# A change to a kernel

A Trainium2 kernel in raw Bass. Each change is traced through the code before it is run; then its result is given, and at the end why.

## The inputs

From the reference program:

~~~python
kernel_name = 'mk_decoder_preln_d2_seqx_r8_7fb845'
~~~

The reference program's inputs, by name, type and shape:

~~~text
x: float32 [64, 64, 256]
ctx_2048: float32 [64, 64, 256]
L0_attn_mu_r: float32 [256]
L0_attn_mu_k: float32 [256]
L0_attn_mu_v: float32 [256]
L0_attn_wkv_w: float32 [256]
L0_attn_wkv_u: float32 [256]
L0_attn_Wr: float32 [256, 256]
L0_attn_Wk: float32 [256, 256]
L0_attn_Wv: float32 [256, 256]
L0_attn_Wo: float32 [256, 256]
L0_xattn_w_in: float32 [192, 64]
L0_xattn_b_in: float32 [192]
L0_xattn_w_out: float32 [64, 64]
L0_xattn_b_out: float32 [64]
L0_xattn_w_ct: float32 [64, 64]
L0_xattn_b_ct: float32 [64]
L0_ffn_w_gate_up: float32 [2048, 256]
L0_ffn_w_proj: float32 [256, 1024]
L1_attn_Wq: float32 [256, 256]
L1_attn_bq: float32 [256]
L1_attn_Wk: float32 [256, 256]
L1_attn_bk: float32 [256]
L1_attn_Wv: float32 [256, 256]
L1_attn_bv: float32 [256]
L1_attn_Wo: float32 [256, 256]
L1_attn_bo: float32 [256]
L1_ffn_Wr: float32 [256, 8]
L1_ffn_Wg: float32 [8, 256, 256]
L1_ffn_Wu: float32 [8, 256, 256]
L1_ffn_Wd: float32 [8, 256, 256]
~~~

## The kernel

This version passes the check below. Parts that the changes do not touch are left out, as marked.

~~~python
from contextlib import ExitStack
import numpy as np
import concourse.bass as bass
from concourse import mybir
F32 = mybir.dt.float32
BF16 = mybir.dt.bfloat16
ALU = mybir.AluOpType
ACT = mybir.ActivationFunctionType
AX = mybir.AxisListType
P = 128
SEQS, T, D = 64, 64, 256
PAIRS = SEQS * T // P
NT = D // P
S2 = P // T
HW = 8
HD = T // HW
# ... lines 17 to 65 left out
    for to in range(P):
# ... lines 67 to 80 left out
def wait(eng, sem, value):
    if isinstance(value, int) and value <= 0:
        return
    eng.wait_ge(sem, value)
# ... lines 85 to 114 left out
def normalise(nc, v, core, out, p, width=1):
    last = None
    for w in range(width):
        last = nc.vector.tensor_scalar(out[:, w, :] if width > 1 else out,
                                       core.x[:, p + w, :], core.stat[:, p + w, 0:1],
                                       core.stat[:, p + w, 1:2], ALU.subtract, ALU.mult)
# ... lines 121 to 123 left out
        self.core = core
# ... lines 125 to 139 left out
def load_x(core, x_dram, const_dram, first, others, zeros, tiles):
    nc = core.nc
    parts, each = 4, PAIRS // 4
    with ExitStack() as ctx:
# ... lines 144 to 154 left out
        with nc.Block() as block:
# ... lines 156 to 193 left out
            def _(g):
# ... lines 195 to 199 left out
                nc.gpsimd.tensor_tensor(var[:], core.stat[:, :, 1], core.eps.broadcast_to([P, PAIRS]),
                                        ALU.add).then_inc(rstd, 1)
                g.wait_ge(rstd, 1)
                nc.gpsimd.tensor_tensor(core.stat[:, :, 1], var[:], core.mhalf.broadcast_to([P, PAIRS]),
                                        ALU.pow).then_inc(rstd, 1)
def wide_attention(core, name, ctx_dram, w=None, later=None):
    nc, c, ps = core.nc, core.c, core.ps
    banded = w is not None
    NHS = S2 * HW
    width = WIN if banded else D
    RING = 2
    LEAD = 3
    QUAD = 4
    QUADS = NHS // QUAD
    COLS = P // QUAD
    BANK_T, BANK_O, BANK_N, BANK_PREP, BANK_END = 2, 4, 5, 6, 7
    TURNS = 2 * QUADS
    ALIGNED = 4
    SUM_ROW = 2 * HD
    TURN = 0, 2, 1, 3
# ... lines 220 to 228 left out
    with ExitStack() as ctx:
# ... lines 230 to 238 left out
        parts = sb("parts", [P, 2, PARTS, D], BF16)
        rest = sb("rest", [P, 2, D])
        scratch = [core.nc.dram_tensor(f"{name}_rows{u}", (2, P, ROWS, D), BF16).ap() for u in range(2)]
        qp = [[sb(f"qp{u}{s}", [P, HW, D], BF16) for s in range(S2)] for u in range(2)]
        kp = [[sb(f"kp{u}{s}", [P, HW, D], BF16) for s in range(S2)] for u in range(2)]
        mx = [sb(f"mx{s}", [P, MX]) for s in range(S2)]
        mrest = sb("mrest", [P, MX])
        mparts = sb("mparts", [P, P], BF16)
        mrow = [sb(f"mrow{s}", [PARTS * MX, P], BF16) for s in range(S2)]
        ident16 = sb("ident16", [P, P], BF16)
        vs = [sb(f"vs{u}", [P, NHS, NT, COLS]) for u in range(2)]
        pr = [sb(f"pr{r}", [P, NT, D]) for r in range(2 * QUAD)]
        o_sb = sb("o", [P, 2, D])
        o_rows = core.nc.dram_tensor(f"{name}_o_rows", (P, 2 * D), F32).ap()
        inv_rows = core.nc.dram_tensor(f"{name}_inv_rows", (NHS, D), F32).ap()
        sums = sb("sums", [P, NHS * D // P])
        inv = sb("inv", [P, NHS * D // P])
        rden = sb("rden", [P, D])
        on = sb("on", [P, D])
        if banded:
            band16 = sb("band16", [P, NT, WIN], BF16)
            masked = sb("masked", [P, NT, WIN], BF16)
            tick = sb("tick", [P, 1])
            gate = sb("gate", [P, D])
            y = sb("y", [P, D])
        fin = Finish(core, name, ctx)
        landed = [sem(f"ctx_landed{u}") for u in range(2)]
        stored = [sem(f"stored{u}") for u in range(2)]
        placed, rows_in = per_buffer("placed"), per_buffer("rows_in")
        preset, k_preset = sem("preset"), sem("k_preset")
        normed, projected, qk_ready, v_made, vo_ready = (sem(n) for n in ("normed", "projected", "qk", "v_made", "vo"))
        rounded, left_over = sem("rounded"), sem("left_over")
        scores, maxed, max_parts, max_turned, max_kept = (sem(n) for n in ("scores", "maxed", "max_parts", "max_turned", "max_kept"))
        scores_t, exped, multiplied, o_kept, aligned, normal = (sem(n) for n in ("scores_t", "exped", "multiplied", "o_kept", "aligned", "normal"))
        o_stored, sums_in, inverted, inv_stored, inv_in = (sem(n) for n in ("o_stored", "sums_in", "inverted", "inv_stored", "inv_in"))
        gated_mm, gated, out_mm = (sem(n) for n in ("gated_mm", "gated", "out_mm"))
        def idx(p, j):
            return nth(p, NHS, j)
        def run(p, s):
            return nth(p, S2, s)
        def there(p):
            return not (isinstance(p, int) and p >= PAIRS)
        def masked_by_product(h):
            return h % 4 == 3
        def next_head(p, u, j):
            return (p, u, j) if j < NHS else (p + 1, 1 - u, j - NHS)
        with nc.Block() as block:
            @block.sync
            def _(sp):
                def load_context(p, u):
                    if banded:
                        wait(sp, gated, 2 * (p - 1))
                        to = enc[u][:]
                    else:
                        wait(sp, v_made, p - 1)
                        to = qk[u][:, 1, :]
                    sp.dma_start(to, ctx_dram.rearrange("(n s) t d -> n (s t) d", s=S2)[p]).then_inc(landed[u], 16)
                def store(p, u):
                    sp.wait_ge(left_over, 2 * (p + 1))
                    for s in range(S2):
                        if p >= 2:
                            sp.wait_ge(placed[u][s], by_parity(p - 2, u, 64))
                    at = 0
                    for part, n in Q_ROWS:
                        src = parts[:, 0, part, :].rearrange("p (a d) -> p a d", a=1).broadcast_to([P, n, D])
                        sp.dma_start(scratch[u][0, :, at:at + n, :], src).then_inc(stored[u], 16)
                        at += n
                    at = 0
                    for n in K_ROWS:
                        sp.dma_start(scratch[u][1, :, at:at + n, :], parts[:, 1, 0:n, :]).then_inc(stored[u], 16)
                        at += n
                def place(p, u, s):
                    if s == 0:
                        sp.wait_ge(stored[u], by_parity(p, u, 96))
                    wait(sp, scores_t, idx(p - 2, HW * (s + 1)))
                    for m, to in enumerate((qp, kp)):
                        for a in range(QUADS // 2):
                            src = scratch[u][m].rearrange("(g h d) r x -> h (d r) g x", g=QUAD, h=QUADS)[TURN[s * QUADS // 2 + a]]
                            sp.dma_start(to[u][s][0:ROWS * HD, a * QUAD:(a + 1) * QUAD, :], src).then_inc(placed[u][s], 16)
                def place_maxima(p, u, s):
# ... lines 319 to 357 stand in the diff
                        load_context(p, u)
                load_context(0, 0)
                if not banded:
                    load_context(1, 1)
                sp.wait_ge(preset, 1)
                for p in range(2):
                    sp.wait_ge(k_preset, p + 1)
                    store(p, p)
                    for s in range(S2):
                        place(p, p, s)
                if not banded:
# ... lines 369 to 378 stand in the diff
                    s, h = divmod(j, HW)
                    if h == 0:
                        pe.wait_ge(placed[u][s], by_parity(p, u, 64))
                    wait(pe, maxed, idx(p, j) - len(SCORES) + 1)
                    for mt in range(NT):
                        lo = mt * BAND if banded else 0
                        out = ps[:, SCORES[idx(p, j) % len(SCORES)], mt * D:mt * D + width]
                        by_product = banded and masked_by_product(h)
                        mm = nc.tensor.matmul(out, qp[u][s][0:R_MAX, h, mt * P:(mt + 1) * P],
                                              kp[u][s][0:R_MAX, h, lo:lo + width], start=True, stop=not by_product)
                        if by_product:
                            mm = nc.tensor.matmul(out, ident16[:], band16[:, mt, :], start=False, stop=True)
                    mm.then_inc(scores, 1)
                def make_scores_t(p, u, j):
                    s, h = divmod(j, HW)
                    if h == 0:
                        pe.wait_ge(rows_in[u][s], by_parity(p, u, 16))
                    wait(pe, exped, idx(p, j) - RING + 1)
                    for nt in range(NT):
                        lo = nt * BAND if banded else 0
                        out = ps[:, BANK_T + j % RING, nt * D:nt * D + width]
                        mm = nc.tensor.matmul(out, kp[u][s][:, h, nt * P:(nt + 1) * P], qp[u][s][:, h, lo:lo + width],
                                              start=True, stop=not banded)
                        if banded:
                            mm = nc.tensor.matmul(out, ident16[:], band16[:, nt, :], start=False, stop=True)
                    mm.then_inc(scores_t, 1)
                def multiply(p, u, part):
                    t, nt = divmod(part, NT)
                    if nt == 0:
                        pe.wait_ge(exped, idx(p, QUAD * (t + 1)))
                    if part == 0:
                        pe.wait_ge(vo_ready, p + 1)
                        wait(pe, o_kept, p)
                    first = t % 2 == 0 and nt == 0
                    q = slice(0, D) if first or not banded else slice(nt * BAND, nt * BAND + WIN)
                    for g in range(QUAD):
                        out = ps[g * COLS:(g + 1) * COLS, BANK_O, t // 2 * D + q.start:t // 2 * D + q.stop]
                        mm = nc.tensor.matmul(out, vs[u][:, QUAD * g + TURN[t], nt, :], pr[(QUAD * t + g) % (2 * QUAD)][:, nt, q],
                                              start=first, stop=(t % 2 == 1 and nt == NT - 1), tile_position=(0, g * COLS))
                    mm.then_inc(multiplied, 1)
                def align(p):
                    pe.wait_ge(o_kept, p + 1)
                    wait(pe, normal, p)
                    for half in range(2):
                        at = C_SELECT + half * P
                        mm = nc.tensor.matmul(ps[:, BANK_N, 0:D], c[:, at:at + P], o_sb[:, half, :],
                                              start=(half == 0), stop=(half == 1))
                    mm.then_inc(aligned, 1)
                def project(p, u):
                    pe.wait_ge(normed, p + 1)
                    wait(pe, qk_ready, p)
                    wait(pe, max_kept, run(p - 2, 0) + 1)
                    nc.tensor.matmul(ps[:, BANK_PREP, 0:D], w["q"], xn[u][:], start=True, stop=True)
                    nc.tensor.matmul(ps[:, BANK_PREP, D:2 * D], w["k"], xn[u][:], start=True, stop=True).then_inc(projected, 1)
                def make_values(p, u):
                    wait(pe, max_kept, run(p, 0))
                    if banded:
                        if p == 0:
                            pe.wait_ge(qk_ready, 2)
                        for nt in range(NT):
                            mm = nc.tensor.matmul(ps[:, BANK_PREP, nt * P:(nt + 1) * P], xn[u][:, nt * P:(nt + 1) * P], w["v"],
                                                  start=True, stop=True)
                    else:
                        pe.wait_ge(landed[u], by_parity(p, u))
                        wait(pe, vo_ready, p)
                        for nt in range(NT):
                            mm = nc.tensor.transpose(ps[:, BANK_PREP, nt * P:(nt + 1) * P], qk[u][:, 1, nt * P:(nt + 1) * P], core.ident)
                    mm.then_inc(v_made, 1)
                def turn_maxima(p, s):
                    pe.wait_ge(max_parts, nth(run(p, s), 4, 4))
                    wait(pe, max_kept, run(p, s))
                    if s == 0:
                        pe.wait_ge(vo_ready, p + 1)
                    elif banded and there(p + 2):
                        pe.wait_ge(qk_ready, p + 3)
                    nc.tensor.transpose(ps[:, BANK_PREP, 0:P // 2].bitcast(BF16), mparts[:], ident16[:]).then_inc(max_turned, 1)
                def gate_product(p):
                    pe.wait_ge(normal, p + 1)
                    wait(pe, fin.made, nth(p - 1, 3, 1))
                    nc.tensor.matmul(ps[:, BANK_END, 0:D], w["out"], on[:], start=True, stop=True).then_inc(gated_mm, 1)
# ... lines 459 to 461 left out
                def step(p, u, first, last):
                    for j in range(NHS):
                        ahead = next_head(p, u, j + RING)
                        if there(ahead[0]):
                            make_scores_t(*ahead)
                        ahead = next_head(p + 1, 1 - u, j + LEAD)
                        if there(ahead[0]):
# ... lines 469 to 481 left out
                        if banded and j == 10 and there(p + 3):
# ... lines 483 to 492 left out
                for j in range(NHS):
# ... lines 494 to 510 left out
            def _(v):
# ... lines 512 to 536 left out
                def invert(p):
                    v.wait_ge(sums_in, 16 * (p + 1))
                    wait(v, inv_stored, 16 * p)
                    nc.vector.reciprocal(inv[:], sums[:]).then_inc(inverted, 1)
                def normal_o(p):
                    v.wait_ge(aligned, p + 1)
                    v.wait_ge(inv_in, 16 * (p + 1))
# ... lines 544 to 547 left out
                    nc.vector.tensor_tensor(on[:], ps[:, BANK_N, 0:D], rden[:], ALU.mult).then_inc(normal, 1)
# ... lines 549 to 554 left out
                def new_x(p, u):
# ... lines 556 to 559 left out
                    else:
                        v.wait_ge(normal, p + 1)
                        nc.vector.tensor_tensor(core.x[:, p, :], on[:], core.x[:, p, :], ALU.add).then_inc(fin.made, 1)
                    fin.statistics(nc, v, p)
                def values(p, u):
# ... lines 565 to 567 left out
                    for nt in range(NT):
                        for a in range(2):
                            of_heads = lambda t: t.rearrange("p (g a b d) -> p g a b d", g=QUAD, a=2, b=2)[:, :, a, :, :]
                            src = of_heads(ps[:, BANK_PREP, nt * P:(nt + 1) * P])
                            base = vs[u][:, 2 * a, nt, a * HD:(a + 1) * HD]
                            out = bass.AP(base.tensor, base.offset, [list(base.ap[0]), [QUAD * head, QUAD], [head, 2], [1, HD]])
                            if banded:
                                ins = nc.vector.tensor_tensor(out, src, of_heads(w["b_v"]), ALU.add)
                            else:
                                ins = nc.vector.tensor_copy(out, src)
                    ins.then_inc(vo_ready, 1)
                def step(p, u, first, last):
                    for j in range(NHS):
                        ahead = next_head(p + 1, 1 - u, j + LEAD)
                        if there(ahead[0]):
                            maxima(ahead[0], ahead[2])
                        if j == 4 and not last:
                            values(p + 1, 1 - u)
                        if j == (5 if banded else 3) and there(p + 3):
                            normalise_q(p + 3, 1 - u)
                        if j == 8 and not first:
                            invert(p - 1)
                        if j == 13 and not first:
                            normal_o(p - 1)
                        if j == 15 and not first and not banded:
                            new_x(p - 1, 1 - u)
                        if j == 1 and p >= 2 and banded:
                            gate_by_context(p - 2, u)
                        if j == 5 and p >= 2 and banded:
                            new_x(p - 2, u)
                normalise_q(0, 0)
                normalise_q(1, 1)
                nc.vector.memset(mparts[:], 0.0)
                nc.vector.tensor_copy(ident16[:], core.ident)
                if banded:
                    nc.vector.tensor_copy(band16[:].rearrange("p a b -> p (a b)"), c[:, C_BAND:C_BAND + NT * WIN])
                for u in range(2):
                    for s in range(S2):
                        ins = nc.vector.memset(qp[u][s][:].rearrange("p h d -> p (h d)").bitcast(F32), 0.0)
                ins.then_inc(preset, 1)
                for u in range(2):
                    ins = nc.vector.memset(vs[u][:].rearrange("p a b c -> p (a b c)"), 0.0)
                ins.then_inc(preset, 1)
                v.wait_ge(preset, 2)
                for u in range(2):
                    for nt in range(NT):
                        for a in range(2):
                            base = vs[u][:, 2 * a, nt, SUM_ROW + a:SUM_ROW + a + 1]
                            ins = nc.vector.memset(bass.AP(base.tensor, base.offset, [list(base.ap[0]), [QUAD * NT * COLS, QUAD], [NT * COLS, 2], [1, 1]]), 1.0)
                if banded:
                    for r in range(2 * QUAD):
                        for nt in range(NT):
                            lo = WIN if nt == 0 else 0
                            ins = nc.vector.memset(pr[r][:, nt, lo:lo + D - WIN], 0.0)
                ins.then_inc(preset, 1)
                v.wait_ge(preset, 3)
                values(0, 0)
                normalise_q(2, 0)
                for j in range(NHS):
                    maxima(0, j)
                for j in range(LEAD):
                    maxima(1, j)
                over(v, PAIRS, step)
                if banded:
                    gate_by_context(PAIRS - 2, 0)
                    new_x(PAIRS - 2, 0)
                invert(PAIRS - 1)
                normal_o(PAIRS - 1)
                if banded:
                    gate_by_context(PAIRS - 1, 1)
                new_x(PAIRS - 1, 1)
            @block.scalar
            def _(a):
                def exponentials(p, j):
                    a.wait_ge(scores_t, idx(p, j) + 1)
                    wait(a, multiplied, TURNS * p + 2 * (j // QUAD) - 2)
                    src = ps[:, BANK_T + j % RING, :].rearrange("p (a m) -> p a m", a=NT)[:, :, 0:width]
                    base = pr[j % (2 * QUAD)][:, 0, 0:width]
                    out = bass.AP(base.tensor, base.offset, [list(base.ap[0]), [D + (BAND if banded else 0), NT], [1, width]])
                    nc.scalar.activation(out, src, ACT.Exp, scale=HD ** -0.5).then_inc(exped, 1)
                def keep_o(p):
                    a.wait_ge(multiplied, TURNS * (p + 1))
# ... lines 650 to 655 stand in the diff
                    nc.scalar.activation(qk[u][:, 0, :], ps[:, BANK_PREP, 0:D], ACT.Identity, bias=w["b_q"])
                    nc.scalar.activation(qk[u][:, 1, :], ps[:, BANK_PREP, D:2 * D], ACT.Identity, bias=w["b_k"]).then_inc(qk_ready, 1)
                def round_1(p, u):
                    if banded:
                        a.wait_ge(qk_ready, p + 1)
                    else:
                        a.wait_ge(normed, p + 1)
                        a.wait_ge(landed[u], by_parity(p, u))
                    if not (isinstance(p, int) and p < 1):
                        a.wait_ge(stored[1 - u], by_parity(p - 1, 1 - u, 96))
                    nc.scalar.activation(parts[:, :, 0, :], qk[u][:], ACT.Copy).then_inc(rounded, 1)
                def round_2(p):
                    a.wait_ge(left_over, 2 * p + 1)
                    nc.scalar.activation(parts[:, :, 1, :], rest[:], ACT.Copy).then_inc(rounded, 1)
                def keep_maxima(p, u, s):
                    a.wait_ge(max_turned, run(p, s) + 1)
                    if not (isinstance(p, int) and p < 1):
                        a.wait_ge(rows_in[1 - u][s], by_parity(p - 1, 1 - u, 16))
                    nc.scalar.activation(mrow[s][:], ps[0:PARTS * MX, BANK_PREP, 0:P // 2].bitcast(BF16), ACT.Copy).then_inc(max_kept, 1)
                def step(p, u, first, last):
                    for j in range(NHS):
                        if j == 2 and not first:
                            keep_o(p - 1)
# ... lines 679 to 684 stand in the diff
                            keep_maxima(p + 1, 1 - u, 0)
                        if there(p + 3):
                            if banded and j == 10:
                                projections(p + 3, 1 - u)
                            if j == (11 if banded else 7):
                                round_1(p + 3, 1 - u)
                            if j == (13 if banded else 9):
                                round_2(p + 3)
                for p in range(2):
                    if banded:
                        projections(p, p)
                    round_1(p, p)
                    round_2(p)
                keep_maxima(0, 0, 0)
                if banded:
                    projections(2, 0)
                round_1(2, 0)
                round_2(2)
                a.wait_ge(preset, 3)
                for j in range(RING):
# ... lines 705 to 715 stand in the diff
                    did = lambda k: g.wait_ge(max_parts, nth(run(p, s), 4, k))
                    one = c[:, C_ONE:C_ONE + 1].broadcast_to([P, MX])
                    wait(g, max_turned, run(p, s))
                    g.wait_ge(maxed, idx(p, HW * (s + 1)))
                    nc.gpsimd.tensor_tensor(mparts[:, 0:MX], mx[s][:], one, ALU.mult).then_inc(max_parts, 1)
                    did(1)
                    nc.gpsimd.tensor_tensor(mrest[:], mx[s][:], mparts[:, 0:MX], ALU.subtract).then_inc(max_parts, 1)
                    did(2)
                    nc.gpsimd.tensor_tensor(mparts[:, MX:2 * MX], mrest[:], one, ALU.mult).then_inc(max_parts, 1)
                    did(3)
                    nc.gpsimd.tensor_tensor(mparts[:, 2 * MX:3 * MX], mrest[:], mparts[:, MX:2 * MX], ALU.subtract).then_inc(max_parts, 1)
# ... lines 727 to 734 stand in the diff
                        fin.reciprocal_std(nc, g, p - 1)
                    if banded and p >= 2:
                        fin.reciprocal_std(nc, g, p - 2)
                    if 0 <= p - LATER_FROM < len(later_loads):
                        to, of = later_loads[p - LATER_FROM]
                        g.dma_start(to, of).then_inc(later_landed, 16)
                for u in range(2):
# ... lines 742 to 753 stand in the diff
WIDE_SHAPES = {"q": P, "k": P, "v": P, "out": P, "ct": P, "b_v": P, "b_q": 1, "b_k": 1, "b_out": 1, "b_ct": 1}
def wide_weights(core, w, w_in, b_in, w_out, b_out, w_ct, b_ct, stage):
    loads, zeros, tiles = [], [], []
    def twice(n, of):
        nat = core.sb(f"wide_{n}_rows", [P, P], ctx=stage)
        zeros.append(nat[:])
        for s in range(S2):
            loads.append((nat[s * T:(s + 1) * T, s * T:(s + 1) * T], of))
        return nat
    for i, n in enumerate("qkv"):
        tiles.append((w[n], twice(n, w_in[i * T:(i + 1) * T, :])[:]))
    tiles.append((w["out"], twice("out", w_out)[:]))
    zeros.append(w["ct"])
    for s in range(S2):
        loads.append((w["ct"][s * T:(s + 1) * T, s * T:(s + 1) * T], w_ct))
    col = lambda v, lo: v[lo:lo + T].rearrange("(p a) -> p a", a=1)
    for n, of, lo in (("b_q", b_in, 0), ("b_k", b_in, T), ("b_out", b_out, 0), ("b_ct", b_ct, 0)):
        for s in range(S2):
            loads.append((w[n][s * T:(s + 1) * T, :], col(of, lo)))
    for s in range(S2):
        loads.append((w["b_v"][:, s * T:(s + 1) * T], broadcast_row(b_in, 2 * T, T)))
    return loads, zeros, tiles
def square_weights(core, name, out, weights, stage):
    loads, tiles = [], []
    for i, wd in enumerate(weights):
        nat = core.sb(f"{name}_rows{i}", [P, NT, D], ctx=stage)
        loads.append((nat[:], wd.rearrange("(t o) i -> o t i", o=P)))
        for ot in range(NT):
            for it in range(NT):
                tiles.append((out[i][:, it, ot * P:(ot + 1) * P], nat[:, ot, it * P:(it + 1) * P]))
    return loads, [], tiles
def gated_mlp(core, name, chunks, gate_w, up_w, down_w, router=None, out_dram=None, landed=None):
    nc, c, ps = core.nc, core.c, core.ps
    moe = router is not None
    C = chunks
    BANK_G, BANK_D, BANK_X, BANK_L = 0, 2, 4, 5
    TURN, EVAC, ROUTE = (2, 3, 4) if moe else (0, 0, 2)
    with ExitStack() as ctx:
        def sb(n, shape, dt=F32):
            return core.sb(f"{name}_{n}", shape, dt, ctx=ctx)
        def sem(n):
            return core.sem(f"{name}_{n}")
        xn = [sb(f"xn{u}", [P, D]) for u in range(2)]
        xt = [sb(f"xt{u}", [P, NT, P]) for u in range(2 if moe else 1)]
        th = [sb(f"tanh{r}", [P, D]) for r in range(2)]
        tg = [sb(f"tg{r}", [P, D]) for r in range(2)]
        h = [sb(f"h{r}", [P, D]) for r in range(2)]
        normed, x_turned, x_ready = sem("normed"), sem("x_turned"), sem("x_ready")
        gu_made, tanhed, hidden, downed = sem("gate_up"), sem("tanh"), sem("hidden"), sem("down")
        if moe:
            acc = [sb(f"acc{u}", [P, D]) for u in range(2)]
            lmax, lsum, rsum, prob = sb("lmax", [P, 1]), sb("lsum", [P, 1]), sb("rsum", [P, 1]), sb("prob", [P, E8])
            ex = sb("ex", [P, E8])
            beats, ties, tie_low, ahead = (sb(n, [P, E8, E8]) for n in ("beats", "ties", "tie_low", "ahead"))
            rank, chosen = sb("rank", [P, E8]), sb("chosen", [P, E8])
            csum, rcsum = sb("csum", [P, 1]), sb("rcsum", [P, 1])
            wt = [sb(f"weight{u}", [P, E8]) for u in range(2)]
            logits, routed, route_exp, added = sem("logits"), sem("routed"), sem("route_exp"), sem("added")
            left = [sem(f"out_left{u}") for u in range(2)]
            ROUTED = 12
        else:
            parts = [sb(f"parts{u}", [P, 3, NT, P], BF16) for u in range(2)]
            rest = sb("rest", [P, NT, P])
            rounded, left_over = sem("rounded"), sem("left_over")
            sq = [sb(f"sq{r}", [P, D]) for r in range(2)]
            ssq = sb("ssq", [P, D])
            ms, inv = sb("ms", [P, 1]), sb("inv", [P, 1])
            squared, summed, ms_made, inv_made = sem("squared"), sem("summed"), sem("ms"), sem("inv")
            fin = Finish(core, name, ctx)
            SQ = 2 * C - 1
        def idx(p, j):
            return nth(p, C, j)
        with nc.Block() as block:
            @block.tensor
            def _(pe):
                def turn_x(p, u):
                    pe.wait_ge(normed, p + 1)
                    wait(pe, x_ready, p)
                    for kt in range(NT):
                        mm = nc.tensor.transpose(ps[:, BANK_X, kt * P:(kt + 1) * P], xn[u][:, kt * P:(kt + 1) * P], core.ident)
# ... lines 834 to 933 left out
            def _(v):
# ... lines 935 to 965 left out
                def route(p, u):
# ... lines 967 to 980 left out
                    of_j = prob[:].rearrange("p (a j) -> p a j", a=1).broadcast_to([P, E8, E8])
                    of_i = prob[:].rearrange("p (i a) -> p i a", a=1).broadcast_to([P, E8, E8])
# ... lines 983 to 990 left out
                def new_x(p, u):
                    v.wait_ge(inv_made, p + 1)
                    v.wait_ge(downed, idx(p, C))
                    nc.vector.scalar_tensor_tensor(out=core.x[:, p, :], in0=ps[:, BANK_D + u, 0:D], scalar=inv[:],
# ... lines 995 to 1045 left out
            else:
                @block.gpsimd
                def _(g):
                    def step(p, u, first, last):
                        for j in range(C):
                            if j == 2 and not first:
                                g.wait_ge(ms_made, p)
                                nc.gpsimd.tensor_tensor(inv[:], ms[:], core.mhalf, ALU.pow).then_inc(inv_made, 1)
# ... lines 1054 to 1065 left out
                    nc.gpsimd.tensor_tensor(inv[:], ms[:], core.mhalf, ALU.pow).then_inc(inv_made, 1)
# ... lines 1067 to 1069 left out
def load_ternary(core, ctx, w_gu, w_proj):
    nat = core.sb("tern_rows", [P, TERNARY_SETS, WIDE], ctx=ctx)
    loads, gu_sets = [], TERNARY_SETS - NT
    for i in range(TERNARY_SETS):
        if i < gu_sets:
            rows = WIDE // D
            src = w_gu.rearrange("(r p) d -> p r d", p=P)[:, i * rows:(i + 1) * rows, :]
            loads.append((nat[:, i, :].rearrange("p (r d) -> p r d", d=D), src))
# ... lines 1078 to 1080 left out
def ternary_weights(core, ctx, nat, landed):
# ... lines 1082 to 1087 left out
    with ExitStack() as stage:
# ... lines 1089 to 1108 left out
        spread = lambda t: t.rearrange("p (g a) -> p g a", a=1).broadcast_to([P, wide // GROUP, GROUP])
# ... lines 1110 to 1161 left out
        for m, of in enumerate((wg, wu)):
# ... lines 1163 to 1171 left out
        self.core = core
# ... lines 1173 to 1190 left out
def routed_experts(core, name, experts, regions, out_dram, landed, free):
# ... lines 1192 to 1217 left out
    with ExitStack() as ctx:
# ... lines 1219 to 1226 left out
        first, second = (sb(n, [P, GROUPS, G, E8]) for n in ("first", "second"))
        sel = sb("sel", [P, GROUPS, G, E8], BF16)
        before, ones = (sb(n, [P, P], BF16) for n in ("before", "ones"))
# ... lines 1230 to 1242 left out
        to = [sb(f"to{r}", [P, 1], I32) for r in range(RB)]
# ... lines 1244 to 1249 left out
        numbered, normed, copied, x_kept, logits = (sem(n) for n in ("numbered", "normed", "copied", "x_kept", "logits"))
        turned, xb_kept = sem("turned"), sem("xb_kept")
        routed, route_exp, placed = sem("routed"), sem("route_exp"), sem("placed")
        counted, tabled = sem("counted"), sem("tabled")
# ... lines 1254 to 1264 left out
        order = [("pair", p) for p in range(PP)] + [("block", n) for n in range(3)]
# ... lines 1266 to 1280 left out
        with nc.Block() as block:
# ... lines 1282 to 1312 left out
            def _(pe):
# ... lines 1314 to 1327 left out
                def places(g):
# ... lines 1329 to 1336 left out
                    for q in range(g // PER * PER, g):
                        for i in range(G):
                            nc.tensor.matmul(ps[:, BANK_P, 0:G * E8].rearrange("p (i e) -> p i e", e=E8), ones[:],
                                             sel[:, q, i:i + 1, :].broadcast_to([P, G, E8]), start=False, stop=False)
                    for i in range(G - 1):
                        mm = nc.tensor.matmul(ps[:, BANK_P, (i + 1) * E8:G * E8].rearrange("p (i e) -> p i e", e=E8), ones[:],
                                              sel[:, g, i:i + 1, :].broadcast_to([P, G - 1 - i, E8]), start=False, stop=(i == G - 2))
# ... lines 1344 to 1463 left out
            def _(v):
                tt = nc.vector.tensor_tensor
                wide = lambda t: t[:].rearrange("p (i a) -> p i a", a=1).broadcast_to([P, G, E8])
# ... lines 1467 to 1476 left out
                def ranks(g):
# ... lines 1478 to 1484 left out
                    of_j = prob[:].rearrange("p g (a j) -> p g a j", a=1).broadcast_to([P, G, E8, E8])
                    of_i = prob[:].rearrange("p g (i a) -> p g i a", a=1).broadcast_to([P, G, E8, E8])
                    lower = c[:, C_LOWER:C_LOWER + E8 * E8].rearrange("p (a i j) -> p a i j", a=1, i=E8).broadcast_to([P, G, E8, E8])
# ... lines 1488 to 1527 left out
                def block_table(part):
                    did = lambda k: v.wait_ge(tabled, TABLE * part + k)
                    starts = c[:, C_STARTS:C_STARTS + REGION // P].rearrange("p (a i) -> p a i", a=1).broadcast_to([P, E8, REGION // P])
# ... lines 1531 to 1536 left out
                    tt(over_start[:], tokens[:].rearrange("p (e a) -> p e a", a=1).broadcast_to([P, E8, REGION // P]), starts, ALU.is_gt).then_inc(tabled, 1)
# ... lines 1538 to 1540 left out
                    tt(upto[:], table8(C_UPTO), n_blocks[:].rearrange("p (a e) -> p a e", a=1).broadcast_to([P, E8, E8]), ALU.mult).then_inc(tabled, 1)
# ... lines 1542 to 1544 left out
                    tt(past[:], number.rearrange("p (b a) -> p b a", a=1).broadcast_to([P, BLOCKS, E8]),
                       ends[:].rearrange("p (a e) -> p a e", a=1).broadcast_to([P, BLOCKS, E8]), ALU.is_ge).then_inc(tabled, 1)
# ... lines 1547 to 1554 left out
                    by_pair = begin[:].rearrange("p (a e) -> p a e", a=1).broadcast_to([P, PP, E8])
# ... lines 1556 to 1645 left out
def time_mixing(core, name, weights, mu, decay, bonus):
# ... lines 1647 to 1659 left out
    with ExitStack() as ctx:
# ... lines 1661 to 1683 left out
        before = lambda t: t[:, :, 0:T]
        flat = lambda t: t[:].rearrange("p r l -> p (r l)")
        rows = lambda bank: ps[:, bank, :].rearrange("p (r t) -> p r t", t=T)
        def there(q):
            return not (isinstance(q, int) and q >= UNITS)
        with nc.Block() as block:
            @block.tensor
            def _(pe):
# ... lines 1692 to 1720 left out
                def step(q, u, first, last):
                    if not last:
                        project(q + 1, 1 - u)
                    if there(q + 2):
# ... lines 1725 to 1732 left out
            def _(a):
# ... lines 1734 to 1761 left out
                def step(q, u, first, last):
                    if not last:
                        keep_products(q + 1, 1 - u)
                    if there(q + 2):
# ... lines 1766 to 1777 left out
            def _(v):
# ... lines 1779 to 1829 left out
                def step(q, u, first, last):
# ... lines 1831 to 1833 left out
                    if there(q + 2):
# ... lines 1835 to 1870 left out
            def _(g):
# ... lines 1872 to 1892 left out
                def reciprocal_std(q):
# ... lines 1894 to 1896 left out
                    nc.gpsimd.tensor_tensor(rs[:], var, core.eps.broadcast_to([P, 2]), ALU.add).then_inc(rstd, 1)
                    g.wait_ge(rstd, nth(q, 2, 1))
                    nc.gpsimd.tensor_tensor(var, rs[:], core.mhalf.broadcast_to([P, 2]), ALU.pow).then_inc(rstd, 1)
# ... lines 1900 to 1908 left out
def causal_attention(core, name, weights, b_q, b_k, b_v, b_o, regions):
# ... lines 1910 to 1914 left out
    BANK_X, BANK_QK, BANK_V, BANK_S, BANK_T, BANK_O = 0, 1, 2, 3, 5, 7
    PAIR_OF = [ht * 4 + 2 * r + a for r in range(2) for ht in range(NT) for a in range(2)]
    SM = 2
    with ExitStack() as ctx:
# ... lines 1919 to 1932 left out
        on = sb("on", [P, D])
# ... lines 1934 to 1940 left out
        multiplied, summed, normal, o_turned, o_ready, out_mm, biased = (
            sem(n) for n in ("multiplied", "summed", "normal", "o_turned", "o_ready", "out_mm", "biased"))
        def there(p):
            return not (isinstance(p, int) and p >= PAIRS)
        with nc.Block() as block:
            @block.tensor
            def _(pe):
# ... lines 1948 to 1970 left out
                def make_scores(p, u):
                    wait(pe, soft, nth(p - 1, SM, SM))
                    for r in range(2):
                        nc.tensor.matmul(ps[:, BANK_S + r, :], ident16[:], causal16[:].rearrange("p (a n) -> p a n", a=1).broadcast_to([P, NH // 2, T]),
# ... lines 1975 to 1990 left out
                def multiply(p, u):
                    pe.wait_ge(copied, p + 1)
                    pe.wait_ge(v_ready, p + 1)
                    wait(pe, normal, p)
# ... lines 1995 to 1999 left out
                def turn_output(p):
                    pe.wait_ge(normal, p + 1)
                    pe.wait_ge(x_ready, p + 4 if there(p + 3) else PAIRS)
# ... lines 2003 to 2011 left out
                def step(p, u, first, last):
                    if not last:
                        make_scores(p + 1, 1 - u)
                    if there(p + 2):
# ... lines 2016 to 2019 left out
                    if there(p + 2):
# ... lines 2021 to 2024 left out
                    if there(p + 2):
# ... lines 2026 to 2036 left out
            def _(a):
# ... lines 2038 to 2063 left out
                def step(p, u, first, last):
                    if there(p + 2):
# ... lines 2066 to 2069 left out
                    if there(p + 2):
# ... lines 2071 to 2081 left out
            def _(v):
# ... lines 2083 to 2097 left out
                def less_maximum(p):
                    wait(v, exped, p)
                    v.wait_ge(soft, nth(p, SM, 1))
                    nc.vector.tensor_tensor(sh[:], heads(), top[:].rearrange("p (h a) -> p h a", a=1).broadcast_to([P, NH, T]), ALU.add).then_inc(soft, 1)
                def normal_o(p):
# ... lines 2103 to 2107 left out
                    nc.vector.tensor_tensor(on[:].rearrange("p (h a w) -> p h a w", a=2, w=DH), of[:, :, 0:2 * DH].rearrange("p h (a w) -> p h a w", a=2),
                                            rtotal[:].rearrange("p (h a b) -> p h a b", a=2, b=1).broadcast_to([P, HP, 2, DH]), ALU.mult).then_inc(normal, 1)
# ... lines 2110 to 2117 left out
                def step(p, u, first, last):
                    if there(p + 2):
# ... lines 2120 to 2129 left out
                    if there(p + 2):
# ... lines 2131 to 2141 left out
                nc.vector.tensor_tensor(bias4[:], b_k[:].rearrange("p (t a) -> p t a", a=1).broadcast_to([P, NT, FOUR]),
                                        head4[:].rearrange("p (t a) -> p t a", t=1).broadcast_to([P, NT, FOUR]), ALU.mult).then_inc(preset, 1)
# ... lines 2144 to 2167 left out
        core = Core(nc, ctx)
# ... lines 2169 to 2216 left out
~~~

## The check

Each version is built for the chip and then run in the instruction-level simulator with its race detector on. The run must end, and the outputs must be finite and agree with the reference within bounds. A version can fail by a data race, a semaphore race, a deadlock, NaN or inf, wrong values, a read of memory that it has not written, or a refusal by the build. The simulator fills memory that was never written with NaN and refuses most reads of bytes that still belong to an earlier tile. The race detector takes semaphore waits and drains, with what follows from them, as order. Queue order serves between TensorE's matmuls and transposes, except in the row-tile case below; on another engine it does not order a compute instruction's write after an earlier compute instruction's read, whatever the distance. It also counts as data races, when nothing orders them, two engines on one PSUM bank and 32-partition quadrant, reads included; two matmuls from different row tiles of one tiling mode into one bank and quadrant; and two Pool instructions in which different Q7 cores both read or both write the same 16 partitions, the cores being counted from each operand's start partition. A wait on an engine's compute instruction covers its earlier compute instructions. Most reads of SBUF or PSUM bytes last written under another tensor's name are refused, padding included.

## Change 1, to the kernel above

~~~diff
--- before.py
+++ after.py
@@ -319,39 +319,23 @@
                     sp.wait_ge(max_kept, run(p, s) + 1)
                     rows = qp[u][s][R_MAX:R_MAX + PARTS, :, :].rearrange("r h (m n) -> r (h m) n", n=P)
                     sp.dma_start(rows, mrow[s][:]).then_inc(rows_in[u][s], 16)
-                def store_outputs(p):
-                    sp.wait_ge(o_kept, p + 1)
-                    sp.dma_start(o_rows, o_sb[:].rearrange("p a b -> p (a b)")).then_inc(o_stored, 16)
                 def load_sums(p):
                     sp.wait_ge(o_stored, 16 * (p + 1))
                     wait(sp, inverted, p)
                     src = o_rows.rearrange("(g r) x -> g r x", g=QUAD)[:, SUM_ROW:SUM_ROW + 2, :].rearrange("g r (k i) -> g r k i", i=NHS * D // P)
                     sp.dma_start(sums[:], src).then_inc(sums_in, 16)
-                def store_inverses(p):
-                    sp.wait_ge(inverted, p + 1)
-                    sp.dma_start(inv_rows.rearrange("h (k i) -> (h k) i", i=NHS * D // P), inv[:]).then_inc(inv_stored, 16)
-                def load_inverses(p):
-                    sp.wait_ge(inv_stored, 16 * (p + 1))
-                    wait(sp, normal, p)
-                    src = inv_rows.rearrange("h (a x) -> h a x", a=1).broadcast_to([NHS, HD, D])
-                    sp.dma_start(rden[:], src).then_inc(inv_in, 16)
                 def step(p, u, first, last):
                     place_maxima(p, u, 1)
                     if there(p + 2):
                         store(p + 2, u)
                     if not banded and there(p + 3):
                         load_context(p + 3, 1 - u)
-                    if not first:
-                        store_outputs(p - 1)
                     if there(p + 2):
                         place(p + 2, u, 0)
                     if not first:
                         load_sums(p - 1)
                     if not last:
                         place_maxima(p + 1, 1 - u, 0)
-                    if not first:
-                        store_inverses(p - 1)
-                        load_inverses(p - 1)
                     if there(p + 2):
                         place(p + 2, u, 1)
                     if banded and not first:
@@ -369,10 +353,7 @@
                     load_context(2, 0)
                 place_maxima(0, 0, 0)
                 over(sp, PAIRS, step)
-                store_outputs(PAIRS - 1)
                 load_sums(PAIRS - 1)
-                store_inverses(PAIRS - 1)
-                load_inverses(PAIRS - 1)
             @block.tensor
             def _(pe):
                 def make_scores(p, u, j):
@@ -650,6 +631,9 @@
                     wait(a, aligned, p)
                     wait(a, o_stored, 16 * p)
                     nc.scalar.activation(o_sb[:].rearrange("p a b -> p (a b)"), ps[:, BANK_O, :], ACT.Copy).then_inc(o_kept, 1)
+                def store_outputs(p):
+                    a.wait_ge(o_kept, p + 1)
+                    a.dma_start(o_rows, o_sb[:].rearrange("p a b -> p (a b)")).then_inc(o_stored, 16)
                 def projections(p, u):
                     a.wait_ge(projected, p + 1)
                     wait(a, left_over, 2 * (p - 1))
@@ -679,6 +663,8 @@
                         ahead = next_head(p, u, j + RING)
                         if there(ahead[0]):
                             exponentials(ahead[0], ahead[2])
+                        if j == 2 and not first:
+                            store_outputs(p - 1)
                         if j == 0:
                             keep_maxima(p, u, 1)
                         if j == 8 and not last:
@@ -705,11 +691,21 @@
                     exponentials(0, j)
                 over(a, PAIRS, step)
                 keep_o(PAIRS - 1)
+                store_outputs(PAIRS - 1)
             @block.gpsimd
             def _(g):
-                def left_overs(p, u):
+                def store_inverses(p):
+                    g.wait_ge(inverted, p + 1)
+                    g.dma_start(inv_rows.rearrange("h (k i) -> (h k) i", i=NHS * D // P), inv[:]).then_inc(inv_stored, 16)
+                def load_inverses(p):
+                    g.wait_ge(inv_stored, 16 * (p + 1))
+                    wait(g, normal, p)
+                    src = inv_rows.rearrange("h (a x) -> h a x", a=1).broadcast_to([NHS, HD, D])
+                    g.dma_start(rden[:], src).then_inc(inv_in, 16)
+                def first_left_over(p, u):
                     g.wait_ge(rounded, 2 * p + 1)
                     nc.gpsimd.tensor_tensor(rest[:], qk[u][:], parts[:, :, 0, :], ALU.subtract).then_inc(left_over, 1)
+                def second_left_over(p):
                     g.wait_ge(rounded, 2 * p + 2)
                     nc.gpsimd.tensor_tensor(parts[:, :, 2, :], rest[:], parts[:, :, 1, :], ALU.subtract).then_inc(left_over, 1)
                 def split_maxima(p, s):
@@ -727,8 +723,14 @@
                 def step(p, u, first, last):
                     if not last:
                         split_maxima(p + 1, 0)
+                    if not first:
+                        store_inverses(p - 1)
                     if there(p + 3):
-                        left_overs(p + 3, 1 - u)
+                        first_left_over(p + 3, 1 - u)
+                    if not first:
+                        load_inverses(p - 1)
+                    if there(p + 3):
+                        second_left_over(p + 3)
                     if not last:
                         split_maxima(p + 1, 1)
                     if not banded and not first:
@@ -742,12 +744,16 @@
                     for s in range(S2):
                         ins = nc.gpsimd.memset(kp[u][s][:].rearrange("p h d -> p (h d)").bitcast(F32), MINUS_ONES)
                     ins.then_inc(k_preset, 1)
-                    left_overs(u, u)
+                    first_left_over(u, u)
+                    second_left_over(u)
                 g.wait_ge(preset, 1)
                 split_maxima(0, 0)
-                left_overs(2, 0)
+                first_left_over(2, 0)
+                second_left_over(2)
                 split_maxima(0, 1)
                 over(g, PAIRS, step)
+                store_inverses(PAIRS - 1)
+                load_inverses(PAIRS - 1)
                 if banded:
                     fin.reciprocal_std(nc, g, PAIRS - 2)
                 fin.reciprocal_std(nc, g, PAIRS - 1)
~~~

### Trace

1. The diff, hunk by hunk.
 - SP loses `store_outputs`, `store_inverses` and `load_inverses`, both in `step` and in the tail. It keeps `load_sums`.
 - ACT gains `store_outputs` (`o_sb` to `o_rows`, `o_stored`), called at j == 2 after `exponentials`, and once after the final `keep_o`.
 - Pool gains `store_inverses` (`inv` to `inv_rows`, `inv_stored`) and `load_inverses` (`inv_rows` to `rden`, `inv_in`).
 - `left_overs` is split into `first_left_over` and `second_left_over`, in the prologue too.
 - Pool `step` interleaves these with the splits. Its tail issues the two inverse transfers for pair 63 before the remaining `reciprocal_std` calls.

2. Operands. `o_sb` to `o_rows` is F32 to F32 with 128 leading rows, and ACT may issue plain DMAs. `inv` is [128, 16*256/128] = [128, 32], F32, and `rden` is [128, 256], F32, from a repeated source [16, 8, 256]. The Trainium skill (DMA: Bandwidth & Descriptors) has GpSimd issue SWDGE DMAs, and a source may repeat while no destination element does. Rows are 128 B and 1 KiB, so descriptors are few. No PSUM operand reaches a DMA, and no allocation is added.

3. ACT's own order. At step p, j == 2: `keep_o(p-1)`, then `exponentials(p,4)`, then `a.wait_ge(o_kept, p)`. That wait is met by the earlier activation on the same engine, so it cannot block for ever, and it covers the read of `o_sb`. The next `keep_o(p)` has `wait(a, o_stored, 16 * p)` before rewriting `o_sb`. In numbers: store 0 brings 16 and `keep_o(1)` waits for 16; store 62 brings 1008 and `keep_o(63)` waits for 1008. The tail store brings 1024, which `load_sums(63)` awaits. One store is in flight at a time, so the increments cannot mix.

4. Can `store_outputs(p)` overwrite `o_rows` while `load_sums(p-1)` reads it, now that they sit on different queues? `keep_o(p)` waits for `multiplied` 8(p+1). The last products need `exped` idx(p,16), hence `scores_t(p,15)`, made at PE step p, j = 13. Before it, at j = 12, PE has made scores (p+1,15), which wait for `maxed` idx(p+1,15)-len(SCORES)+1. The length line is left out. Banks 2 to 7 are named for other uses, so two score banks are the natural reading: maxima (p+1,13), Vector j = 10. With three it would be (p+1,12), j = 9. Both come after `invert(p-1)` at j = 8, which waited for `sums_in` 16p. The load has finished, with a trip to spare. For p = 63 no scores of a next pair exist in step 63, so that chain does not apply. 

5. Correcting step 4 for p = 63: is `load_sums(62)` finished before the tail store? `keep_o(63)` also has `wait(a, aligned, 63)`, that is `align(62)`, whose only own wait on Vector is `normal` 62, so it gives the inverse of pair 61. Other links must serve. `invert(62)` is Vector step 63, j = 8, and feeds `normal_o(62)`. `load_sums(62)` itself is issued after SP's `place(p+2,...)` is skipped. SP then issues `load_sums(63)` only after `o_stored` 1024, with `wait(sp, inverted, 63)`, which protects `sums` but not the store. Under the old code the store of pair 63 likewise followed `load_sums(62)` on SP with no completion wait: `sp.wait_ge(o_kept, 64)` and then the DMA. The old wait set is therefore the same for this pair: `o_kept` 64 alone guards the DRAM write, while SP issue order is not completion order by the DMA page. Moving the store removes only SP's issue order. Whether the residual order exists depends on PE's closing steps (lines 469 to 481 and 494 to 510 are left out), such as where `align(62)` and other waits on Vector fall. The printed lines do not decide it. In time, pair 62's sums are fetched early in step 63, while `keep_o(63)` follows all its 16 heads.

6. Inverse buffers. `store_inverses(p)` waits `inverted` p+1. The invert comes on Vector after `normal_o(p-1)`, which has waited `inv_in` 16p. So `inv_rows` is no longer being read by load p-1. `invert(p)` waits `inv_stored` 16p before rewriting `inv`. `load_inverses(p)` waits `inv_stored` 16(p+1) and `normal` p before rewriting `rden`. For p = 0 the second wait is skipped, and `rden` has no reader. At p = 63 the values are 1024 and 63. Each semaphore has one DMA in flight, ordered by these waits.

7. Does Pool close a cycle? At step p: `split_maxima(p+1,0)` needs maxima (p+1,7), Vector j = 4. `store_inverses(p-1)` needs `invert(p-1)`, Vector j = 8, which needs `sums_in`. SP reaches `load_sums(p-1)` after `store(p+2)`, needing `left_over` 2(p+3) from Pool step p-1, and `place(p+2,u,0)`, needing `scores_t` idx(p,8), made at PE j = 5. `o_stored` comes from ACT j = 2. Vector j = 5 begins `mx[1]`, whose earlier reader `split_maxima(p,1)` lies in Pool step p-1. None needs Pool past its new wait.

8. Does ACT block before serving that chain? Plain form: `round_2(p+3)` at j = 9 waits for the first left-over, now behind `invert(p-1)`. By j = 9 ACT has issued `exponentials(p,11)`. PE at j = 8 makes `scores_t(p,10)`, needing `exped` for head 8 only. Vector j = 8 can therefore finish. Banded form: `round_2` is at j = 13, later still. `keep_maxima(p+1,...,0)` at j = 8 needs the first split, which precedes the new wait.

9. `load_inverses(p-1)` follows `first_left_over(p+3)`, fed by `round_1` at ACT j = 7 or 11. `normal_o(p-1)` stands at Vector j = 13 and needs `inv_in`. For banded j = 11, ACT needs `scores_t(p,13)`, PE j = 11, and `projections(p+3)` after PE j = 10; Vector has supplied `normalise_q(p+3)` at j = 5. No part needs Vector j = 13. In trips with p+3 >= 64 the left-overs vanish and the inverse calls stay.

10. Left-overs. `rest` is written by the first part; the second still waits `rounded` 2p+2, after `round_2` waited `left_over` 2p+1. The order across Q7 cores holds through ACT. Counts remain two per pair. The prologue keeps the old sequence for 0, 1 and 2.

11. Tails. Pool waits for `invert(63)`; in the banded form Vector first does pair 62's gate and `new_x`, which precede the Pool tail's `reciprocal_std(62)`. Inside `Finish`, the statistics waits are left out. Pair 61's `reciprocal_std` was already issued in step 63, so a wait on it is met. Then `normal_o(63)` gets `inv_in` 1024.

12. Weighing. No deadlock, mixed increment or illegal operand follows. The riskiest new access is ACT's overwrite of `o_rows`, closed for ordinary trips by `maxed` through `multiplied`; its last trip rests on left-out PE lines. The forecast is a pass, with a data race as the leftover risk.

Verdict before the run: it passes the check (chance of passing: 83 in 100).

### Result

The version failed with a data race.

~~~text
RaceCondition: Single-core race (core 0)
WRITE(xattn1_o_rows) without proper synchronization with prior op READ(xattn1_o_rows) that updates xattn1_sums_in to 496, but this WRITE only waited on xattn1_sums_in >= 480 since its last clear or decrement (32 increments before that are not counted). Both are SDMA packets (numbered per (queue, engine) ring, over the whole run, in the order their producers registered them): prior is packets on HWDGE queue of SP (qSPDynamicHW) engines 0,1,2,3 (#1175 on engine 0); current is packets on HWDGE queue of Activation (qActDynamicHW) engines 0,1,2,3,4,5,6,7,8,9,10,11,12,13,14,15 (#67 on engine 0): dif [cut]
Prior Instruction I-27752 :  SP DMACopy wait:S[xattn1_inverted]>=30 out=[dt.float32@xattn1_sums_set:[[32, 128], [1, 1], [1, 32]]] in=[dt.float32@xattn1_o_rows_set+8192:[[16384, 4], [32, 32], [1, 32]]] queue=qSPDynamicHW mode=Copy oob_is_err=True cce_op=AluOpType.bypass single_packet=False ant_dge_precooked=False  update:S[xattn1_sums_in]+=16
Current Instruction I-36550 : ACT DMACopy wait:S[xattn1_o_kept]>=32 out=[dt.float32@xattn1_o_rows_set:[[512, 128], [1, 512]]] in=[dt.float32@xattn1_o_set:[[512, 128], [1, 512]]] queue=qActDynamicHW mode=Copy oob_is_err=True cce_op=AluOpType.bypass single_packet=False ant_dge_precooked=True  update:S[xattn1_o_stored]+=16
~~~

## Trying a fix

Step 5 names this pair. `PAIRS` is 32, so current `o_kept` >= 32 is `store_outputs(31)`; prior `sums_in` 496 is `load_sums(30)`, known only to 480. The lost order was SP's `store_inverses(30)` waiting for `inverted` 31, which step 5 overlooked. The store needs `sums_in` 16 * p.

~~~diff
--- before.py
+++ after.py
@@ -634,4 +634,5 @@
                 def store_outputs(p):
                     a.wait_ge(o_kept, p + 1)
+                    wait(a, sums_in, 16 * p)
                     a.dma_start(o_rows, o_sb[:].rearrange("p a b -> p (a b)")).then_inc(o_stored, 16)
                 def projections(p, u):
~~~

The last store now waits for 496, the full count of `load_sums(30)`. For ordinary trips the load of pair p-1 needs nothing from ACT beyond step p, while the store of pair p runs later, so no cycle closes. The next increment of `sums_in` follows this store through `o_stored`, so the count cannot mix. The other moved transfers keep their `inverted`, `inv_stored` and `normal` waits. A second fault hidden behind this one is the leftover risk. Chance of passing: 91 in 100.

The patched version passed the check.

The run confirms that waiting for the earlier load's full count closes the race, and that the added wait causes no deadlock; the patched version was not run on a chip. The patch cures the fault and gives up no part of the change, only an overlap of the store with an unfinished load, which would be the fault itself. The message concerns the last pair, so a wait before the tail `store_outputs(PAIRS - 1)` alone would be another place. That was not run, and it leans on step 4's chain for the ordinary trips, in which the length of `SCORES` is left out.

## Why change 1 failed

Semaphore waits make order. Issue order puts a later DMA's write after an earlier DMA's read only within one ring, that is one queue of one DMA engine. Here the read is on SP's queue, engines 0 to 3, and the write on ACT's queue, engines 0 to 15, so no ring is shared; even on SP's queue only the packets on engines 0 to 3 would have been ordered. Before the change, SP's passed wait on `invert(30)` carried that instruction's own `sums_in` wait to the tail store. The Trainium skill (DMA: Bandwidth & Descriptors) says nothing orders DMAs across engines, so a late load on a chip could take pair 31's sums for pair 30; not run, and the distance in time makes it unlikely.

The trace in hindsight. Step 4 saw that the `maxed` chain fails for the last pair. Step 5 looked at the right place but went wrong there: it wrote that under the old code "`o_kept` 64 alone guards the DRAM write". That overlooked the removed `store_inverses(p - 1)` in SP's `step`, and called the lost order mere issue order when it was completion order. Listing the waits of each removed call would have shown it.

The same step fell back on time ("fetched early") and left the question undecided; step 12 still forecast a pass. The patched version supplies the order by a wait on the load itself, with no need of the left-out PE lines.

The count of pairs was also wrong: 64 * 64 // 128 is 32. Step 3's 1008 and 1024 are 496 and 512, as is the 1024 of steps 5, 6 and 11, the last pair is 31, and step 9's limit is `p+3` >= 32. Step 4's chain for ordinary trips is consistent with the message, though its "with a trip to spare" is too wide: from Vector j = 8 of step p to ACT j = 2 of step p+1 is less than a trip, and step 6's closing of `inv_rows` stands.

To carry over. When a DMA moves to another engine's queue, list every wait the old queue had passed before it, those of neighbouring removed calls included, and test in the last trip, where look-ahead work stops, whether other order replaces each one that kept two conflicting accesses apart.
